# Forward pass of a two-layer mixed transformer block over eight sequences

A Trainium2 kernel in raw Bass, and a series of changes to it. Each change is traced through the code, then its result is given.

The sync engine loads weights into five `RAW` slots, and the Pool engine (for two late slots the scalar and vector engines) splits each into a high and a low float32r part in `WH` and `WL`. The tensor engine fills PSUM banks for projections (`pj`), scores, turned probabilities (`tp`), attention values (`pv`) and outputs (`ou`), and the scalar and vector engines drain them into SBUF operands and the residual `X`. The `ffn`, `l0x` and `l1a` stages run through `halves`, which overlaps the projections of one half-batch with the later steps of the half before. Every hand-over is a counted semaphore: tables such as `PJ`, `OU`, `SC` and `PV` give each stage its starting count, so a wait for a number names one particular fill or drain. Several buffers share bytes through `FSF`, `MF` and the closed `ExitStack` groups, and the same counts keep those uses apart.

## The inputs

The reference program's inputs, by name, type and shape:

~~~text
x: float32 [8, 128, 512]
ctx_4096: float32 [8, 128, 512]
fside_Bx32xSxS2_0: float32 [8, 32, 128, 128]
mask_BxSxS2_bk0: bool [8, 128, 128]
L0_attn_up_w: float32 [128, 512]
L0_attn_gate_w: float32 [128, 512]
L0_attn_local_point: float32 [128]
L0_attn_local_approx_output: float32 [512, 128]
L0_attn_fuse_weight: float32 [512, 128, 6]
L0_attn_discount_factor: float32 [6]
L0_attn_ffn_gate_w: float32 [1248, 512]
L0_attn_ffn_up_w: float32 [1248, 512]
L0_attn_ffn_down_w: float32 [512, 1248]
L0_xattn_Wq: float32 [512, 4096]
L0_xattn_Wk: float32 [512, 4096]
L0_xattn_Wv: float32 [512, 4096]
L0_xattn_Wo: float32 [4096, 512]
L0_ffn_W_org: float32 [512, 512]
L0_ffn_lora_down: float32 [8, 512, 64]
L0_ffn_lora_up: float32 [8, 64, 512]
L0_ffn_lora_keys: float32 [8, 128]
L0_ffn_Wq: float32 [128, 512]
L1_attn_qkv_w: float32 [12288, 512]
L1_attn_out_w: float32 [512, 4096]
L1_attn_gate_w: float32 [4096, 512]
L1_attn_norm_w: float32 [4096]
L1_xattn_Wq: float32 [512, 512]
L1_xattn_Wk: float32 [512, 128]
L1_xattn_Wv: float32 [512, 128]
L1_xattn_Wo: float32 [512, 512]
L1_ffn_weight_q3: int8 [8192, 12]
L1_ffn_weight_norm: float32 [8192, 1]
L1_ffn_bias: float32 [512]
~~~

## The kernel

This version passes the check below. Parts that the changes do not touch are left out, as marked.

~~~python
import numpy as np
import concourse.bass as bass
from concourse import mybir
from contextlib import ExitStack
FP32 = mybir.dt.float32
F32R = mybir.dt.float32r
I32 = mybir.dt.int32
U8 = mybir.dt.uint8
ACT = mybir.ActivationFunctionType
ALU = mybir.AluOpType
AX = mybir.AxisListType
P = 128
B, S, D = 8, 128, 512
T = B * S
KC = D // P
HALF = T // 2
HB = B // 2
NSLOT, PIECE = 5, 1024
TAYLOR = 7
FG = 5
FPAD = FG * 256
HG = 16
E, R = 8, 64
KVH, GQ, HD = 8, 4, 16
EPS = 1e-5
MASKED = 1e30
PJ_PER = dict(ln=B, taylor=4, ffn=FG * 8, l0x=HG * 16, l0f=8, l1a=HG * 20, l1xv=4, l1x=4 * KC, l1f=4)
PJ_ORDER = ["ln0", "taylor", "ffn", "ln1", "l0x", "ln2", "l0f", "ln3", "l1a", "ln4", "l1xv", "l1x", "l1f", "ln5"]
OU_PER = dict(taylor=B, ffn=FG * B, l0x=HG * B, l0f=2 * B, l1a=HG * B, l1x=B, l1f=B)
OU_ORDER = ["taylor", "ffn", "l0x", "l0f", "l1a", "l1x", "l1f"]
CONSTS_IN = ["identity", "local_point", "discount", "bias", "lora_keys", "lora_wq", "expert_rows", "norm_w",
             "one", "block_mask", "q3", "q3_norm"]
FFN_STEPS = [("F", 0), ("F", 1), ("O", 0), ("F", 2), ("O", 1), ("F", 3), ("O", 2), ("O", 3)]
# ... lines 34 to 38 left out
def halves(engine, groups, half):
    last = groups - 1
    half((0, 0), None)
    with engine.Fori(0, last) as i:
        half((i, 1), (i, 0))
        half((i + 1, 0), (i, 1))
    half((last, 1), (last, 0))
    half(None, (last, 1))
# ... lines 47 to 57 left out
PJ = starts(PJ_ORDER, PJ_PER)
HI = starts(PJ_ORDER, {k: v if k in ("ln", "l1x", "l1f") else 2 if k == "l1xv" else 0 for k, v in PJ_PER.items()})
OU = starts(OU_ORDER, OU_PER)
SC = dict(l0x=0, l1a=HG * B, l1x=2 * HG * B)
PV = dict(l0x=0, l1a=HG * B, l1x=2 * HG * B)
TP = dict(l0x=0, l1x=HG * B)
SLOT = dict(
# ... lines 65 to 73 left out
def build(nc, a):
    ctx = ExitStack()
    with ctx:
        def sb(name, shape, dt=FP32):
            return ctx.enter_context(nc.sbuf_tensor(name, shape, dt))
        def psum(name):
            return ctx.enter_context(nc.psum_tensor(name, [P, 512], FP32))
        def sem(name):
            return ctx.enter_context(nc.semaphore(name))
        RAW = sb("raw", [P, NSLOT, PIECE])
        WH = sb("w_hi", [P, NSLOT, PIECE], F32R)
        WL = sb("w_lo", [P, NSLOT, PIECE], F32R)
        X = sb("x", [P, B, D])
        XTH = sb("xt_hi", [P, KC, T], F32R)
        XTL = sb("xt_lo", [P, KC, T], F32R)
        with ExitStack() as shared:
            Y = shared.enter_context(nc.sbuf_tensor("y", [P, B, D], FP32))
            SQ = shared.enter_context(nc.sbuf_tensor("sumsq", [P, B, 256], FP32))
            G = shared.enter_context(nc.sbuf_tensor("gate", [P, 2, 512], FP32))
            F = shared.enter_context(nc.sbuf_tensor("silu", [P, 2, 512], FP32))
        CH = sb("ctx_hi", [P, KC, T], F32R)
        CL = sb("ctx_lo", [P, KC, T], F32R)
        NA = 3840
        with ExitStack() as shared:
            QK = shared.enter_context(nc.sbuf_tensor("queries_keys", [P, 4, 512], FP32))
            VT = shared.enter_context(nc.sbuf_tensor("values", [P, HB, 256], FP32))
            TA = shared.enter_context(nc.sbuf_tensor("probs_turned", [P, 2, 256], FP32))
        AH = sb("act_hi", [P, NA], F32R)
        AL = sb("act_lo", [P, NA], F32R)
        with ExitStack() as shared:
            FS = shared.enter_context(nc.sbuf_tensor("side", [P, 2, HB, 2, S], FP32))
        KXH = sb("keys_hi", [P, 2, 512], F32R)
        KXL = sb("keys_lo", [P, 2, 512], F32R)
        with ExitStack() as shared:
            M = shared.enter_context(nc.sbuf_tensor("mask_bias", [P, B, S], FP32))
            MI = shared.enter_context(nc.sbuf_tensor("mask_int", [P, B, S // 4], I32))
            QI = shared.enter_context(nc.sbuf_tensor("q3_int", [P, 4, 64, 3], I32))
        VP = sb("values_padded", [P, 2, PIECE], F32R)
        PR = sb("probs", [P, 2, 512])
        DT = sb("decay", [P, 256])
        IDN = sb("identity", [P, P])
        BIAS = sb("bias", [P, D])
        Q3 = sb("q3_packed", [P, 4, 16 * 3], I32)
        QN = sb("q3_norm", [P, 4, 16])
        QT = sb("q3_tmp", [P, 4, 64], I32)
        QU = sb("q3_tmp2", [P, 4, 64], I32)
        QN2 = sb("q3_norm2", [P, 64])
        ST = sb("bn_stats", [P, B, 6])
        MV = sb("bn_mean_var", [P, B, 2])
        VE = sb("var_eps", [P, B])
        SD = sb("std", [P, B])
        RS = sb("rstd", [P, B])
        LP = sb("local_point", [P, 1])
        DC = sb("discount", [P, 6])
        CE = sb("coef_exp", [P, 6])
        MX = sb("row_max", [P, 4, 4])
        NM = sb("neg_max", [P, 4, 4])
        SU = sb("row_sum", [P, 4, 2])
        SM = sb("row_sum_min", [P, 2])
        RC = sb("row_recip", [P, 8])
        KEYS = sb("lora_keys", [P, E])
        LQ = sb("lora_wq", [P, KC, P])
        SEL = sb("expert_rows", [E, KC, P])
        XM = sb("x_sum", [P, KC, B])
        XM2 = sb("x_sum_lo", [P, KC, B])
        XM3 = sb("x_sum_all", [P, KC, B])
        LQT = sb("lora_q", [P, B])
        LS = sb("lora_exp", [B, E])
        LSM = sb("lora_stats", [B, 4])
        LCO = sb("lora_coef", [B, E])
        LCT = sb("lora_coef_t", [E, B])
        LCR = sb("lora_coef_rows", [P, KC, B])
        NW = sb("norm_w", [P, 2 * HG])
        ONE = sb("one", [P, 1])
        BM = sb("block_mask", [P, GQ])
        SS = sb("mean_sq", [P, B])
        SSD = sb("mean_sq_std", [P, B])
        YR = sb("y_scale", [P, B])
# ... lines 152 to 170 left out
        tp_full, pt_hi, tp_done = sem("tp_full"), sem("pt_hi"), sem("tp_done")
        pv_full, ct_hi, pv_done = sem("pv_full"), sem("ct_hi"), sem("pv_done")
        ce_ready, ta_d, ta_k, ta_t, ta_hi, ta_lo = (sem(n) for n in
            ("ce_ready", "ta_d", "ta_k", "ta_t", "ta_hi", "ta_lo"))
        ff_sg, ff_hi, ff_lo = (sem(n) for n in ("ff_sg", "ff_hi", "ff_lo"))
        m_ready, fm_ready = sem("m_ready"), [sem("fm_ready0"), sem("fm_ready1")]
        sx_nm, sx_exp, sx_sm, sx_rc, sx_pn = (sem(n) for n in ("sx_nm", "sx_exp", "sx_sm", "sx_rc", "sx_pn"))
        lf_sum, lf_pe, lf_v, lf_a, lf_hi, lf_lo = (sem(n) for n in
            ("lf_sum", "lf_pe", "lf_v", "lf_a", "lf_hi", "lf_lo"))
        y_zero, la_sg, la_sq, la_sqa, la_gfhi, la_gflo = (
            sem(n) for n in ("y_zero", "la_sg", "la_sq", "la_sqa", "la_gfhi", "la_gflo"))
        la_ss, la_v, la_a, la_y = sem("la_ss"), sem("la_v"), sem("la_a"), sem("la_y")
        pads_zero, pad_ready, on_done, lx_pn = (sem(n) for n in ("pads_zero", "pad_ready", "on_done", "lx_pn"))
        kr_full, kr_hi, kr_lo, kx_ready, lx_max, lx_nm, lx_exp, lx_rc, lx_on = (sem(n) for n in
            ("kr_full", "kr_hi", "kr_lo", "kx_ready", "lx_max", "lx_nm", "lx_exp", "lx_rc", "lx_on"))
        dq, w_deq, bias_added = sem("dq"), sem("w_deq"), sem("bias_added")
        def f32(ap):
            return ap.bitcast(FP32)
        def wslot(t, s, cols):
            return t[:, s, :].rearrange("p (c n) -> p c n", n=cols)
# ... lines 191 to 194 left out
        def tile_b(t):
            return t[:, 3584:3840]
        def grp(t, m):
            return t[:, m * 512:(m + 1) * 512]
# ... lines 199 to 203 left out
        SUMS = SU[:, :, :].rearrange("p a b -> p (a b)")
        PADS = [(WH[:, 4, :], WL[:, 4, :]), (VP[:, 0, :], VP[:, 1, :])]
        FSF = FS[:, :, :, :, :].rearrange("p a b h s -> p (a b h s)")
        TY = [FSF[:, n * 512:(n + 1) * 512] for n in range(4)]
        MF = M[:, :, :].rearrange("p b s -> p (b s)")
        GT = [FSF[:, 0:256], FSF[:, 256:512]]
        SQT = [FSF[:, 512:768], FSF[:, 768:1024]]
        HF = [MF[:, 0:512], MF[:, 512:1024]]
        SG = PR[:, 0, :]
# ... lines 213 to 218 left out
        def nth(base, i, per, j):
            return i * per + (base + j), (base + j) % 2
# ... lines 221 to 223 left out
        CONSTS = [IDN[:], LP[:], DC[:], BIAS[:], KEYS[:], LQ[:], SEL[:], NW[:], ONE[:], BM[:], Q3[:], QN[:]]
        @block.sync
        def _(sp):
            def load(s, k, src):
                if not isinstance(k, int) or k > 0:
                    sp.wait_ge(w_ready[s], k)
                sp.dma_start(RAW[:, s, :], src).then_inc(w_in[s], 16)
            def load_ctx(n, c):
                if n or c >= 2:
                    sp.wait_ge(c_ready, KC * n + max(c - 1, 0))
                sp.dma_start(FSF[:, (c % 2) * T:(c % 2 + 1) * T], a["ctx_t"][c]).then_inc(c_in[c % 2], 16)
            for n in range(2):
                sp.dma_start(X[:, n * HB:(n + 1) * HB, :],
                             a["x"][n * HB:(n + 1) * HB].rearrange("b p d -> p b d")).then_inc(x_in, 16)
            for dst, name in zip(CONSTS, CONSTS_IN):
                sp.dma_start(dst, a[name]).then_inc(consts_in, 16)
            for s in range(NSLOT):
                load(s, 0, a["taylor_w"][s])
            sp.dma_start(MI[:], a["mask"]).then_inc(mask_in, 16)
            for s in range(3):
                load(s, SLOT["ffn"][s], a["ffn_w"][0, s])
            sp.wait_ge(ta_lo, 2 * TAYLOR)
            load_ctx(0, 0)
            load_ctx(0, 1)
# ... lines 248 to 251 left out
            load_ctx(0, 3)
            sp.wait_ge(c_ready, KC)
            with sp.Fori(0, HG) as i:
                for s in range(4):
                    load(s, i + SLOT["l0x"][s], a["l0x_w"][bass.ds(i, 1), s].rearrange("a p n -> (a p) n"))
                for hf in range(2):
                    sp.wait_ge(sx_nm, i * B + (hf + 1) * HB)
                    sp.dma_start(FS[:, hf].rearrange("p b h s -> p (b h s)"),
                                 a["side"][bass.ds(i, 1), hf].rearrange("a p n -> (a p) n")).then_inc(fs_in[hf], 16)
            for s in range(NSLOT):
                load(s, SLOT["l0f"][s], a["l0f_w"][s])
            load(0, SLOT["l0f_up"], a["l0f_w"][NSLOT])
            with sp.Fori(0, HG) as i:
                for s in range(NSLOT):
                    load(s, i + SLOT["l1a"][s], a["l1a_w"][bass.ds(i, 1), s].rearrange("a p n -> (a p) n"))
                sp.wait_ge(sc_done, i * B + 2 + SC["l1a"])
                sp.dma_start(DT[:], a["decay"][bass.ds(i, 1)].rearrange("a p n -> (a p) n")).then_inc(dt_in, 16)
            for s in range(NSLOT):
                load(s, SLOT["l1x"][s], a["l1x_w"][s])
            sp.wait_ge(la_gflo, HG * B)
            for c in range(KC):
                load_ctx(1, c)
            for s in range(2):
                load(2 + s, SLOT["l1x_o"][s], a["l1x_w"][NSLOT + s])
            for b in range(B):
                sp.wait_ge(x_done, OU["l1f"] + b + 1)
                sp.dma_start(a["out"][b], X[:, b, :]).then_inc(out_done, 16)
            sp.wait_ge(out_done, 16 * B)
        @block.gpsimd
        def _(pool):
            def hold(*waits):
                for s, v in waits:
                    pool.wait_ge(s, v)
                pool.sem_inc(passed, 1)
            def split(s, k, free=None):
                pool.wait_ge(w_in[s], k * 16 + 16)
                hold(*([free] if free else []))
                pool.tensor_tensor(WH[:, s, :], RAW[:, s, :], ONE[:].broadcast_to((P, PIECE)), ALU.mult).then_inc(w_hi[s], 1)
                pool.wait_ge(w_hi[s], k + 1)
                pool.tensor_tensor(WL[:, s, :], RAW[:, s, :], f32(WH[:, s, :]), ALU.subtract).then_inc(w_ready[s], 1)
            def split_ctx(n):
                for c in range(KC):
                    src = FSF[:, (c % 2) * T:(c % 2 + 1) * T]
                    pool.wait_ge(c_in[c % 2], 16 * (2 * n + c // 2 + 1))
                    pool.tensor_tensor(CH[:, c, :], src, ONE[:].broadcast_to((P, T)), ALU.mult).then_inc(c_hi, 1)
                    pool.wait_ge(c_hi, KC * n + c + 1)
                    pool.tensor_tensor(CL[:, c, :], src, f32(CH[:, c, :]), ALU.subtract).then_inc(c_ready, 1)
            pool.wait_ge(consts_in, 16 * len(CONSTS))
            for s in range(NSLOT):
# ... lines 301 to 309 left out
            with pool.Fori(0, HG) as i:
                for s, ahead in enumerate((6, 4, 0)):
                    split(s, i + SLOT["l0x"][s], (pj_full, i * 16 + (PJ["l0x"] - ahead)))
                for hf in range(2):
                    pool.wait_ge(fs_in[hf], i * 16 + 16)
                    for h in range(2):
                        pool.tensor_tensor(FS[:, hf, :, h, :], FS[:, hf, :, h, :], M[:, hf * HB:(hf + 1) * HB, :],
                                           ALU.add).then_inc(fm_ready[hf], 1)
                split(3, i + SLOT["l0x"][3], (ou_full, i * B + OU["l0x"]))
            split(0, SLOT["l0f"][0], (pj_full, PJ["l0x"] + HG * 16 - 6))
# ... lines 320 to 323 left out
            split(0, SLOT["l0f_up"], (ou_full, OU["l0f"] + B))
            pool.memset(Y[:], 0.0).then_inc(y_zero, 1)
            pool.memset(SQ[:], 0.0).then_inc(y_zero, 1)
            pool.wait_ge(ou_full, OU["l0f"] + 2 * B)
            with pool.Fori(0, HG) as i:
# ... lines 329 to 344 left out
            def pair(i, first, last):
                def pad_values(bb):
                    hold((pv_full, i * 16 + (PV["l1x"] + 8 * bb - 8)))
                    for t, pad in zip((AH, AL), PADS[bb % 2]):
                        src = f32(t[:, bass.ds(i * 256 + (V1 + bb * P), P)]).rearrange("p (k w) -> p k w", w=HD)
                        pool.tensor_tensor(pad.rearrange("p (k w) -> p k w", w=P)[:, :, 0:HD], src,
                                           ONE[:].unsqueeze(2).broadcast_to((P, KVH, HD)), ALU.mult).then_inc(pad_ready, 1)
                def block_keys(n, part):
                    t, kx = ((CH, KXH), (CL, KXL))[part]
# ... lines 354 to 377 left out
        def _(pe):
# ... lines 379 to 389 left out
            def layer_norm(l):
                for b in range(B):
                    n = PJ[f"ln{l}"] + b
                    pe.wait_ge(ln_x, B * l + b + 1)
                    pj_free(n)
                    for c in range(KC):
                        last = pe.transpose(pj[n % 2][:, c * P:(c + 1) * P], PR[:, b % 2, c * P:(c + 1) * P], IDN[:])
                    last.then_inc(pj_full, 1)
# ... lines 398 to 405 left out
            XT, C, W, A = (XTH, XTL), (CH, CL), (WH, WL), (AH, AL)
# ... lines 407 to 553 left out
            def l1a_half(now, before):
                for kind, n in L1A_STEPS:
                    if kind in "FS" and now:
                        i, hf = now
                    elif kind in "VO" and before:
                        i, hf = before
                        t = i * B + (hf * HB + n)
                    else:
                        continue
                    if kind == "F" and n < 6:
                        s = (0, 1, 3)[n // 2]
                        if hf == 0 and n % 2 == 0:
                            ready(s, i + SLOT["l1a"][s])
                        project(nth(PJ["l1a"], i, 20, hf * 10 + n), wcols(s, n % 2), wide(XT, hf))
                    elif kind == "F":
                        if hf == 0 and n == 6:
                            ready(2, i + SLOT["l1a"][2])
                        project(nth(PJ["l1a"], i, 20, hf * 10 + n), rows(XT, hf * HB + n - 6), wcols(2, 0, 256, 256), 256)
                    elif kind == "S":
                        pe.wait_ge(pj_done, i * 20 + (PJ["l1a"] + hf * 10 + 4))
                        pe.wait_ge(sc_done, i * B + (SC["l1a"] + hf * HB + 2))
                        for j in range(HB):
                            for h in range(2):
                                last = pe.matmul(score(j)[:, h * S:(h + 1) * S], heads_of(1, h, j), heads_of(0, h, j),
                                                 start=True, stop=True)
                            last.then_inc(sc_full, 1)
                    elif kind == "V":
                        if n == 0:
                            pe.wait_ge(pj_done, i * 20 + (PJ["l1a"] + hf * 10 + 10))
                        pe.wait_ge(sc_done, t + (SC["l1a"] + 3))
                        pe.wait_ge(pv_done, t + (PV["l1a"] + 1))
                        for h in range(2):
                            last = pe.matmul(pv[:, h * S:(h + 1) * S], VT[:, n, h * S:(h + 1) * S],
                                             part(PR, n)[:, h * S:(h + 1) * S], start=True, stop=True)
                        last.then_inc(pv_full, 1)
                    else:
                        m, bank = nth(OU["l1a"], i, B, hf * HB + n)
                        if hf == 0 and n == 0:
                            ready(4, i + SLOT["l1a"][4])
                        pe.wait_ge(la_gflo, t + 1)
                        ou_free(m)
                        for h in range(2):
                            last = mm3(ou[bank][:], both(A, lambda t: tile_b(t)[:, h * S:(h + 1) * S]),
                                       wcols(4, 0, 512, 512)(h), h == 0, h == 1)
                        last.then_inc(ou_full, 1)
# ... lines 599 to 630 left out
            def pair(i, first, last):
# ... lines 632 to 653 left out
                def values(m):
# ... lines 655 to 662 left out
                    mm3(out[:], tuple(t[:, 112 * k:112 * k + P] for t in PADS[bb % 2]),
                        both(A, lambda t: t[:, PT1 + bank * 512:PT1 + (bank + 1) * 512]),
                        k == 0, k == 7).then_inc(pv_full, 1)
                def output(bb):
                    pe.wait_ge(on_done, i * 2 + (2 + bb))
# ... lines 668 to 677 left out
                for m in range(16):
# ... lines 679 to 685 left out
                    if m == 11:
                        if first:
                            pe.wait_ge(w_ready[3], SLOT["l1x_o"][1] + 1)
                        output(0)
                    if m >= 9 and m % 2 and not last:
# ... lines 691 to 711 left out
        def _(act):
            def hi(fill, dst, src, scale=1.0):
                act.wait_ge(pj_full, fill[0] + 1)
                act.activation(dst, src, ACT.Copy, scale=scale).then_inc(pj_hi, 1)
            def layer_norm(l):
                act.wait_ge(ln_var, l + 1)
                act.activation(SD[:], VE[:], ACT.Sqrt).then_inc(ln_std, 1)
                for b in range(B):
                    n, bank = nth(PJ[f"ln{l}"], 0, 0, b)
                    hi((n, bank), XTH[:, :, b * S:(b + 1) * S], pj[bank][:].rearrange("p (c s) -> p c s", c=KC))
            act.sem_inc(lx_exp, 2)
            act.sem_inc(la_sq, 1)
            act.wait_ge(consts_in, 16 * len(CONSTS))
            act.activation(CE[:], DC[:], ACT.Exp, scale=-1.0).then_inc(ce_ready, 1)
            layer_norm(0)
            for hf in range(2):
                for m in range(TAYLOR):
                    if hf:
                        act.wait_ge(*((ta_used, m + 1) if m < TAYLOR - 1 else (ou_full, OU["taylor"] + HB)))
                    act.wait_ge(ta_t, hf * TAYLOR + m + 1)
                    act.activation(grp(AH, m), TY[3 * (m % 2)], ACT.Copy,
                                   scale=CE[:, m - 1:m] if m else 1.0).then_inc(ta_hi, 1)
            def ffn_half(now, before):
                for kind, f in FFN_STEPS:
                    if kind == "F" and now:
# ... lines 737 to 741 left out
                            act.wait_ge(pj_done, n)
                            act.activation(SG, pj[bank][:], ACT.Sigmoid).then_inc(ff_sg, 1)
                        else:
                            act.wait_ge(pj_done, n + 1)
                            if j == 0:
                                act.wait_ge(ou_full, i * B + (OU["ffn"] + hf * HB - HB))
                            act.activation(grp(AH, 2 * hf + j), HF[j], ACT.Copy).then_inc(ff_hi, 1)
            halves(act, FG, ffn_half)
            layer_norm(1)
            act.wait_ge(pj_done, PJ["l0x"])
            def l0x_half(now, before):
                for kind, n in L0X_STEPS:
                    if kind in "FS" and now:
                        i, hf = now
                    elif kind in "TV" and before:
                        i, hf = before
                        t = i * B + (hf * HB + n)
                    else:
                        continue
                    def exps(j):
                        act.wait_ge(sx_nm, i * B + (hf * HB + j + 9))
                        for h in range(2):
                            p = part(PR, j)[:, h * S:(h + 1) * S]
                            last = act.activation(p, p, ACT.Exp, bias=NM[:, j, h:h + 1], accum_out=SU[:, j, h:h + 1])
                        last.then_inc(sx_exp, 1)
                    if kind == "F":
                        fill = nth(PJ["l0x"], i, 16, hf * 8 + n)
                        bank = pj[fill[1]]
                        act.wait_ge(pj_full, fill[0] + 1)
                        if n < 4:
                            act.activation(QK[:, n, :], bank[:], ACT.Copy, scale=S ** -0.5 if n < 2 else 1.0).then_inc(pj_done, 1)
                        else:
                            act.activation(VT[:, n - 4, :], bank[:, 0:256], ACT.Copy).then_inc(pj_done, 1)
                        if n in (6, 7):
                            exps(n - 4)
                    elif kind == "S":
                        exps(0)
                        exps(1)
                    elif kind == "T":
                        act.wait_ge(tp_full, t + 1)
                        act.activation(TA[:, n % 2, :], turned_probs(n), ACT.Copy).then_inc(tp_done, 1)
                    else:
                        act.wait_ge(pv_full, t + 1)
                        act.wait_ge(ou_full, t + OU["l0x"])
                        act.activation(tile_b(AH), pv[:, 0:256], ACT.Copy).then_inc(ct_hi, 1)
            halves(act, HG, l0x_half)
            layer_norm(2)
# ... lines 789 to 791 left out
            for hf in range(2):
                if hf:
                    act.wait_ge(ou_full, OU["l0f"] + B + HB)
                for e in range(KC):
                    n, bank = nth(PJ["l0f"], 0, 0, hf * 4 + e)
                    act.wait_ge(pj_done, n + 1)
                    act.activation(grp(AH, e), TY[bank], ACT.Copy).then_inc(lf_hi, 1)
            layer_norm(3)
            act.wait_ge(y_zero, 2)
            def l1a_half(now, before):
                for kind, n in L1A_STEPS:
                    if kind in "FS" and now:
                        i, hf = now
                    elif kind == "V" and before:
                        i, hf = before
                        t = i * B + (hf * HB + n)
                    else:
                        continue
                    if kind == "F":
                        m, bank = nth(PJ["l1a"], i, 20, hf * 10 + n)
                        act.wait_ge(pj_full, m + 1)
                        if n in (4, 5):
                            act.wait_ge(pv_done, i * B + (PV["l1a"] + hf * HB + 1))
                            act.activation(G[:, n - 4, :], pj[bank][:], ACT.Sigmoid).then_inc(la_sg, 1)
                        else:
                            x = n if n < 4 else n - 2
                            w = 512 if n < 4 else 256
                            act.activation(F[:, x % 2, 0:w], pj[bank][:, 0:w], ACT.Sigmoid).then_inc(la_sg, 1)
                    elif kind == "V":
                        bank = n % 2
                        act.wait_ge(pv_full, t + (PV["l1a"] + 1))
                        act.wait_ge(la_sqa, t + 1)
                        act.activation(SQT[bank], pv[:, 0:256], ACT.Square).then_inc(la_sq, 1)
                        act.wait_ge(pv_done, t + (PV["l1a"] + 2))
                        act.wait_ge(ou_full, t + OU["l1a"])
                        act.activation(tile_b(AH), GT[bank], ACT.Copy).then_inc(la_gfhi, 1)
            halves(act, HG, l1a_half)
            act.wait_ge(la_v, 1)
            act.activation(SSD[:], SS[:], ACT.Sqrt).then_inc(la_a, 1)
            layer_norm(4)
            for hf in range(2):
                if hf:
                    for f in range(2):
                        fill = nth(PJ["l1xv"], 0, 0, 2 + f)
                        hi(fill, AH[:, V1 + f * HALF:V1 + (f + 1) * HALF], pj[fill[1]][:])
                act.wait_ge(kr_full, hf + 1)
                for m, bank in enumerate(key_banks[hf]):
                    act.activation(CH[:, m, hf * HALF:(hf + 1) * HALF], bank[:], ACT.Copy).then_inc(kr_hi, 1)
            for s in range(2, 4):
                act.wait_ge(w_in[s], (SLOT["l1x_o"][s - 2] + 1) * 16)
                act.activation(WH[:, s, :], RAW[:, s, :], ACT.Copy).then_inc(w_hi[s], 1)
            def pair(i, first, last):
                def queries(f):
# ... lines 845 to 855 left out
                def heads(bb):
                    act.wait_ge(pv_full, i * 16 + (PV["l1x"] + 8 * bb + 8))
                    act.wait_ge(ou_full, i * 2 + (OU["l1x"] + bb))
                    act.activation(AH[:, ON1:ON1 + 512], (pv, ou[1])[bb % 2][:], ACT.Copy).then_inc(lx_on, 1)
                if first:
                    for c in range(KC):
                        queries(c)
                    exps(0)
                for m in range(16):
# ... lines 865 to 871 left out
                    act.wait_ge(tp_full, n + 1)
                    act.wait_ge(pv_full, i * 16 + (PV["l1x"] + m - 1))
                    act.activation(AH[:, PT1 + bank * 512:PT1 + (bank + 1) * 512], tp[:], ACT.Copy).then_inc(pt_hi, 1)
                    if m == 1 and not first:
# ... lines 876 to 886 left out
        def _(dve):
            def lo(fill, hi_at, dst, src, hi_part, scale=None):
                dve.wait_ge(pj_hi, hi_at + 1)
                if scale is None:
                    dve.tensor_tensor(dst, src, f32(hi_part), ALU.subtract).then_inc(pj_done, 1)
                else:
                    dve.scalar_tensor_tensor(dst, src, scale, f32(hi_part), ALU.mult, ALU.subtract).then_inc(pj_done, 1)
            def add_output(n, bank, dst):
                dve.wait_ge(ou_full, n + 1)
                dve.tensor_tensor(dst, dst, ou[bank][:], ALU.add).then_inc(x_done, 1)
# ... lines 897 to 902 left out
            def layer_norm(l):
                if l == 4:
                    dve.wait_ge(la_y, B)
                elif l:
                    dve.wait_ge(x_done, OU[{1: "l0x", 2: "l0f", 3: "l1a", 5: "l1f"}[l]])
                if l in (0, 4):
                    for b in range(B):
                        dve.bn_stats(ST[:, b, :], X[:, b, :]).then_inc(ln_stat, 1)
                dve.wait_ge(ln_stat, B * (l + 1))
                for b in range(B):
                    last = dve.bn_aggr(MV[:, b, :], ST[:, b, :])
                last.then_inc(ln_aggr, 1)
                dve.wait_ge(ln_aggr, l + 1)
                dve.tensor_scalar(VE[:], MV[:, :, 1], EPS, None, ALU.add).then_inc(ln_var, 1)
                dve.wait_ge(ln_std, l + 1)
                dve.reciprocal(RS[:], SD[:]).then_inc(ln_rstd, 1)
                dve.wait_ge(ln_rstd, l + 1)
                def turned(b):
                    n, bank = nth(PJ[f"ln{l}"], 0, 0, b)
                    at = (slice(None), slice(None), slice(b * S, (b + 1) * S))
                    lo((n, bank), HI[f"ln{l}"] + b, XTL[at], pj[bank][:].rearrange("p (c s) -> p c s", c=KC), XTH[at])
                for b in range(B):
                    if b >= 2:
                        dve.wait_ge(pj_full, PJ[f"ln{l}"] + b - 1)
                    dve.tensor_scalar(PR[:, b % 2, :], X[:, b, :], MV[:, b, 0:1], RS[:, b:b + 1],
                                      ALU.subtract, ALU.mult).then_inc(ln_x, 1)
                    if b >= 2:
                        turned(b - 2)
                turned(B - 2)
                turned(B - 1)
            def dequantise():
# ... lines 934 to 938 left out
                SHR, SHL, AND, OR = ALU.logical_shift_right, ALU.logical_shift_left, ALU.bitwise_and, ALU.bitwise_or
# ... lines 940 to 1011 left out
            def ffn_half(now, before):
# ... lines 1013 to 1016 left out
                for kind, f in FFN_STEPS:
                    if kind == "F" and now:
# ... lines 1019 to 1027 left out
                        else:
                            dve.wait_ge(pj_full, n + 1)
                            dve.wait_ge(pj_done, n)
                            dve.tensor_tensor(HF[j], HF[j], pj[bank][:], ALU.mult).then_inc(pj_done, 1)
                    if kind == "O" and before:
                        if now and f == 2:
# ... lines 1034 to 1041 left out
            dve.tensor_scalar(MF, MI[:].bitcast(U8).rearrange("p b s -> p (b s)"), -1.0, MASKED,
                              ALU.add, ALU.mult).then_inc(m_ready, 1)
            layer_norm(1)
            def l0x_half(now, before):
                def biased_max(i, hf, j):
                    t = i * B + (hf * HB + j)
                    dve.wait_ge(fm_ready[hf], i * 2 + 2)
                    dve.wait_ge(sc_full, i * B + (hf * HB + 2 * (j // 2) + 2))
                    dve.sem_inc(dve_gate, 1)
                    for h in range(2):
                        last = dve.tensor_tensor_reduce(
                            out=part(PR, j)[:, h * S:(h + 1) * S], in0=score(j)[:, h * S:(h + 1) * S],
                            in1=FS[:, hf, j, h, :], scale=1.0, scalar=-3e38, op0=ALU.add, op1=ALU.max,
                            accum_out=MX[:, j, h:h + 1])
                    last.then_inc(sc_done, 1)
                    dve.wait_ge(sc_done, t + 3)
                    dve.tensor_scalar(NM[:, j, 0:2], MX[:, j, 0:2], -1.0, MASKED / 10,
                                      ALU.mult, ALU.min).then_inc(sx_nm, 1)
                def normalise(i, hf, j):
                    t = i * B + (hf * HB + j)
                    dve.wait_ge(sx_exp, t + 1)
                    dve.tensor_scalar(SM[:], SU[:, j, :], 1e-30, None, ALU.max).then_inc(sx_sm, 1)
                    dve.wait_ge(sx_sm, t + 1)
                    dve.reciprocal(RC[:, 0:2], SM[:]).then_inc(sx_rc, 1)
                    dve.wait_ge(sx_rc, t + 1)
                    p = part(PR, j).rearrange("p (h s) -> p h s", h=2)
                    dve.tensor_tensor(p, p, RC[:, 0:2].unsqueeze(2).broadcast_to((P, 2, S)), ALU.mult).then_inc(sx_pn, 1)
                for kind, n in L0X_STEPS:
                    if kind in "FS" and now:
                        i, hf = now
                    elif kind in "TVO" and before:
                        i, hf = before
                        t = i * B + (hf * HB + n)
                    else:
                        continue
                    if kind == "F":
                        if n in (5, 6):
                            biased_max(i, hf, n - 3)
                    elif kind == "S":
                        biased_max(i, hf, 0)
                        biased_max(i, hf, 1)
                        normalise(i, hf, 0)
                    elif kind == "T":
                        if n + 1 < HB:
                            normalise(i, hf, n + 1)
                    elif kind == "V":
                        dve.wait_ge(ct_hi, t + 1)
                        dve.tensor_tensor(tile_b(AL), pv[:, 0:256], f32(tile_b(AH)), ALU.subtract).then_inc(pv_done, 1)
                    else:
                        m, bank = nth(OU["l0x"], i, B, hf * HB + n)
                        (add_last if isinstance(i, int) and i == HG - 1 else add_output_b)(m, bank, hf * HB + n)
            halves(dve, HG, l0x_half)
            dve.wait_ge(pj_done, PJ["ln2"])
            layer_norm(2)
            dve.wait_ge(pj_done, PJ["ln2"] + B)
            for dst, t in ((XM, XTH), (XM2, XTL)):
                dve.tensor_reduce(dst[:].rearrange("p c b -> p (c b)"),
                                  f32(t[:]).rearrange("p c (b s) -> p (c b) s", b=B), axis=AX.X, op=ALU.add).then_inc(lf_sum, 1)
            dve.wait_ge(lf_sum, 2)
            dve.tensor_tensor(XM3[:], XM[:], XM2[:], ALU.add).then_inc(lf_sum, 1)
            for b in range(B):
                n, bank = nth(OU["l0f"], 0, 0, b)
                add_output(n, bank, X[:, b, :])
            dve.wait_ge(lf_pe, 1)
            dve.tensor_scalar(LQT[:], sc[0][:, 0:B], 1.0 / S, None, ALU.mult).then_inc(lf_v, 1)
            dve.wait_ge(lf_pe, 2)
            dve.tensor_reduce(LSM[:, 0:1], sc[1][0:B, 0:E], axis=AX.X, op=ALU.max).then_inc(lf_v, 1)
            dve.wait_ge(lf_v, 2)
            dve.tensor_scalar(LSM[:, 1:2], LSM[:, 0:1], -P ** -0.5, None, ALU.mult).then_inc(lf_v, 1)
            dve.wait_ge(lf_a, 1)
            dve.reciprocal(LSM[:, 3:4], LSM[:, 2:3]).then_inc(lf_v, 1)
            dve.wait_ge(lf_v, 4)
            dve.tensor_scalar(LCO[:], LS[:], LSM[:, 3:4], None, ALU.mult).then_inc(lf_v, 1)
            dve.wait_ge(lf_pe, 3)
            dve.tensor_copy(LCT[:], sc[0][0:E, 0:B]).then_inc(lf_v, 1)
# ... lines 1117 to 1119 left out
            for hf in range(2):
                for e in range(KC):
                    n, bank = nth(PJ["l0f"], 0, 0, hf * 4 + e)
                    dve.wait_ge(pj_full, n + 1)
                    dve.tensor_tensor(TY[bank].rearrange("p (b s) -> p b s", b=HB),
                                      pj[bank][:].rearrange("p (b s) -> p b s", b=HB),
                                      LCR[:, e, hf * HB:(hf + 1) * HB].unsqueeze(2).broadcast_to((P, HB, S)),
                                      ALU.mult).then_inc(pj_done, 1)
                    dve.wait_ge(lf_hi, hf * 4 + e + 1)
                    dve.tensor_tensor(grp(AL, e), TY[bank], f32(grp(AH, e)), ALU.subtract).then_inc(lf_lo, 1)
                for b in range(HB):
                    n, bank = nth(OU["l0f"], 0, 0, B + hf * HB + b)
                    add_last(n, bank, hf * HB + b)
            layer_norm(3)
            dve.wait_ge(y_zero, 2)
            def l1a_half(now, before):
                def decayed(i, hf, j):
                    t = i * B + (hf * HB + j)
                    if hf == 0 and j == 0:
                        dve.wait_ge(dt_in, i * 16 + 16)
                    dve.wait_ge(sc_full, i * B + (SC["l1a"] + hf * HB + 2 * (j // 2) + 2))
                    dve.tensor_tensor(part(PR, j), score(j), DT[:], ALU.mult).then_inc(sc_done, 1)
                for kind, n in L1A_STEPS:
                    if kind in "FS" and now:
                        i, hf = now
                    elif kind in "VO" and before:
                        i, hf = before
                        t = i * B + (hf * HB + n)
                    else:
                        continue
                    if kind == "F":
                        m, bank = nth(PJ["l1a"], i, 20, hf * 10 + n)
                        dve.wait_ge(la_sg, m + (1 - PJ["l1a"]))
                        if n in (4, 5):
                            g = G[:, n - 4, :]
                            dve.tensor_scalar(g, g, NW[:, bass.ds(i * 2 + (n - 4), 1)], None, ALU.mult).then_inc(pj_done, 1)
                        else:
                            x = n if n < 4 else n - 2
                            dst = QK[:, n, :] if n < 4 else VT[:, n - 6, :]
                            w = dst.shape[1]
                            dve.tensor_tensor(dst, F[:, x % 2, 0:w], pj[bank][:, 0:w], ALU.mult).then_inc(pj_done, 1)
                        if n in (6, 7):
                            decayed(i, hf, n - 4)
                    elif kind == "S":
                        decayed(i, hf, 0)
                        decayed(i, hf, 1)
                    elif kind == "V":
                        bank, b = n % 2, hf * HB + n
                        dve.wait_ge(la_sq, t + 2)
                        dve.tensor_tensor(GT[bank].rearrange("p (h s) -> p h s", h=2),
                                          pv[:, 0:256].rearrange("p (h s) -> p h s", h=2),
                                          G[:, :, n * S:(n + 1) * S], ALU.mult).then_inc(pv_done, 1)
                        dve.tensor_tensor(SQ[:, b, :], SQ[:, b, :], SQT[bank], ALU.add).then_inc(la_sqa, 1)
                        dve.wait_ge(la_gfhi, t + 1)
                        dve.tensor_tensor(tile_b(AL), GT[bank], f32(tile_b(AH)), ALU.subtract).then_inc(la_gflo, 1)
                    else:
                        m, bank = nth(OU["l1a"], i, B, hf * HB + n)
                        add_output(m, bank, Y[:, hf * HB + n, :])
            halves(dve, HG, l1a_half)
            dve.wait_ge(la_ss, 1)
            dve.tensor_scalar(SS[:], tp[:, 0:B], 1.0 / (2 * HG * P), EPS, ALU.mult, ALU.add).then_inc(la_v, 1)
            dve.wait_ge(la_a, 1)
            dve.reciprocal(YR[:], SSD[:]).then_inc(la_v, 1)
            dve.wait_ge(la_v, 2)
            for b in range(B):
                dve.scalar_tensor_tensor(X[:, b, :], Y[:, b, :], YR[:, b:b + 1], X[:, b, :],
                                         ALU.mult, ALU.add).then_inc(la_y, 1)
            layer_norm(4)
            for hf in range(2):
# ... lines 1189 to 1192 left out
            for hf in range(2):
# ... lines 1194 to 1199 left out
                for m, bank in enumerate(key_banks[hf]):
                    dve.wait_ge(kr_hi, hf * KC + m + 1)
                    dve.tensor_tensor(CL[:, m, at], bank[:], f32(CH[:, m, at]), ALU.subtract).then_inc(kr_lo, 1)
            for s in range(2, 4):
                dve.wait_ge(w_hi[s], SLOT["l1x_o"][s - 2] + 1)
                dve.tensor_tensor(WL[:, s, :], RAW[:, s, :], f32(WH[:, s, :]), ALU.subtract).then_inc(w_ready[s], 1)
            def pair(i, first, last):
                def queries(f):
                    fill = nth(PJ["l1x"], i, KC, f)
                    lo(fill, i * KC + (HI["l1x"] + f), q1(AL, f % KC), pj[fill[1]][:, 0:256], q1(AH, f % KC))
                def row_max(m):
# ... lines 1211 to 1214 left out
                    dve.wait_ge(lx_max, i * 16 + (m + 1))
                    dve.tensor_scalar(NM[:, bank, :], MX[:, bank, :], -HD ** -0.5, None, ALU.mult).then_inc(lx_nm, 1)
                def row_recip(m):
                    dve.wait_ge(lx_exp, i * 16 + (m + 3))
                    at = slice(m % 2 * GQ, (m % 2 + 1) * GQ)
                    dve.reciprocal(RC[:, at], SUMS[:, at]).then_inc(lx_rc, 1)
                def turned_lo(m):
                    n, bank = nth(0, i, 16, m)
                    dve.wait_ge(pt_hi, n + 1)
                    at = slice(PT1 + bank * 512, PT1 + (bank + 1) * 512)
                    dve.tensor_tensor(AL[:, at], tp[:], f32(AH[:, at]), ALU.subtract).then_inc(tp_done, 1)
                def heads(bb):
                    dve.wait_ge(lx_on, i * 2 + (bb + 1))
                    at = slice(ON1, ON1 + 512)
                    dve.tensor_tensor(AL[:, at], (pv, ou[1])[bb % 2][:], f32(AH[:, at]), ALU.subtract).then_inc(on_done, 1)
                def add(bb):
                    n = i * 2 + (OU["l1x"] + bb)
                    rows = X[:, bass.ds(i * 2 + bb, 1), :].rearrange("p a d -> p (a d)")
# ... lines 1233 to 1272 left out
def arr(a):
    return np.ascontiguousarray(a)
def blocks(w):
    return w.reshape(-1, P, w.shape[-1]).transpose(1, 0, 2)
def kernel(**inputs):
# ... lines 1278 to 1289 left out
    def in_cols(w):
        return w.reshape(-1, 256, KC, P).transpose(0, 3, 2, 1).reshape(-1, P, PIECE)
    def out_rows(w):
        return w.reshape(-1, 2, P, 512).transpose(0, 2, 1, 3).reshape(-1, P, PIECE)
# ... lines 1294 to 1331 left out
    for name, v in arrays.items():
        v = arr(v)
        sent["in_" + name] = v
        aps[name] = nc.dram_tensor("in_" + name, v.shape, mybir.dt.from_np(v.dtype), kind="ExternalInput").ap()
    aps["out"] = nc.dram_tensor("out_x", (B, S, D), FP32, kind="ExternalOutput").ap()
# ... lines 1337 to 1340 left out
~~~

## The check

Each version is built for the chip and then run in the instruction-level simulator with its race detector on. The run must end, and the outputs must be finite and agree with the reference within bounds. A version can fail by a data race (a PSUM bank conflict among them), a semaphore race, a deadlock, NaN or inf, wrong values, a read of memory that it has not written, or a refusal by the build. The simulator fills memory that was never written with NaN and refuses most reads of bytes that still belong to an earlier tile.

## Change 1, to the kernel above

~~~diff
--- before.py
+++ after.py
@@ -748,7 +748,6 @@
                             act.activation(grp(AH, 2 * hf + j), HF[j], ACT.Copy).then_inc(ff_hi, 1)
             halves(act, FG, ffn_half)
             layer_norm(1)
-            act.wait_ge(pj_done, PJ["l0x"])
             def l0x_half(now, before):
                 for kind, n in L0X_STEPS:
                     if kind in "FS" and now:
~~~

The change removes the scalar engine's `act.wait_ge(pj_done, PJ["l0x"])` between `layer_norm(1)` and `l0x_half`. Two things are to be checked: whether the vector engine's last `pj_done` increments of `layer_norm(1)` are ordered before the scalar engine's first one in `l0x_half`, and whether every `pj` bank and `XTL` slice is finished with or written before the `l0x` projections use it.

`PJ` numbers the projection fills: `ln1` has 52 to 59, `l0x` starts at 60, and `nth` puts fill n in bank n % 2. The vector engine's last step of `layer_norm(1)`, `turned(7)`, reads fill 59 in bank 1 and raises `pj_done` to 60. It waits for the scalar engine's `hi`; the scalar engine does not wait for it. In `l0x_half`, F step 0 then does `act.wait_ge(pj_full, fill[0] + 1)`, which is 61, copies bank 0 into `QK` and raises `pj_done`. Fill 60 reuses the bank of fill 58, so it needs only 59 drains. Nothing puts `turned(7)` before that copy's increment.

Fill 61 goes into bank 1, so the tensor engine has to wait for `pj_done` at 60, meaning that fill 59 is drained. From 59, either `turned(7)` or the copy of fill 60 makes 60. When the copy comes first, the wait can pass while the vector engine is still reading bank 1 for the last slice of `XTL`, and the matmul overwrites that bank. The count no longer names one drain, which is a semaphore race.

Verdict: it fails with a semaphore race.

Result: the version failed with a semaphore race.

~~~text
SemaphoreRace: Activation (I-5528) increments semaphore 137:pj_done from 60 to 61 and is not ordered after PE (I-1757)'s wait for it >= 60, which can be met by DVE (I-7157) (incremented it to 60) and also by this update: on hardware the wait may pass after either.
~~~

## Change 2, to the kernel above

This one passes the check and is taken as given; a later change starts from it.

~~~diff
--- before.py
+++ after.py
@@ -177,8 +177,8 @@
         sx_nm, sx_exp, sx_sm, sx_rc, sx_pn = (sem(n) for n in ("sx_nm", "sx_exp", "sx_sm", "sx_rc", "sx_pn"))
         lf_sum, lf_pe, lf_v, lf_a, lf_hi, lf_lo = (sem(n) for n in
             ("lf_sum", "lf_pe", "lf_v", "lf_a", "lf_hi", "lf_lo"))
-        y_zero, la_sg, la_sq, la_sqa, la_gfhi, la_gflo = (
-            sem(n) for n in ("y_zero", "la_sg", "la_sq", "la_sqa", "la_gfhi", "la_gflo"))
+        y_zero, la_sg, la_gt, la_sqa, la_gfhi, la_gflo = (
+            sem(n) for n in ("y_zero", "la_sg", "la_gt", "la_sqa", "la_gfhi", "la_gflo"))
         la_ss, la_v, la_a, la_y = sem("la_ss"), sem("la_v"), sem("la_a"), sem("la_y")
         pads_zero, pad_ready, on_done, lx_pn = (sem(n) for n in ("pads_zero", "pad_ready", "on_done", "lx_pn"))
         kr_full, kr_hi, kr_lo, kx_ready, lx_max, lx_nm, lx_exp, lx_rc, lx_on = (sem(n) for n in
@@ -269,6 +269,7 @@
             for s in range(NSLOT):
                 load(s, SLOT["l1x"][s], a["l1x_w"][s])
             sp.wait_ge(la_gflo, HG * B)
+            sp.wait_ge(la_sqa, HG * B + 2)
             for c in range(KC):
                 load_ctx(1, c)
             for s in range(2):
@@ -720,7 +721,6 @@
                     n, bank = nth(PJ[f"ln{l}"], 0, 0, b)
                     hi((n, bank), XTH[:, :, b * S:(b + 1) * S], pj[bank][:].rearrange("p (c s) -> p c s", c=KC))
             act.sem_inc(lx_exp, 2)
-            act.sem_inc(la_sq, 1)
             act.wait_ge(consts_in, 16 * len(CONSTS))
             act.activation(CE[:], DC[:], ACT.Exp, scale=-1.0).then_inc(ce_ready, 1)
             layer_norm(0)
@@ -811,7 +811,8 @@
                         m, bank = nth(PJ["l1a"], i, 20, hf * 10 + n)
                         act.wait_ge(pj_full, m + 1)
                         if n in (4, 5):
-                            act.wait_ge(pv_done, i * B + (PV["l1a"] + hf * HB + 1))
+                            if not isinstance(i, int) or i or hf:
+                                act.wait_ge(la_gt, i * B + hf * HB)
                             act.activation(G[:, n - 4, :], pj[bank][:], ACT.Sigmoid).then_inc(la_sg, 1)
                         else:
                             x = n if n < 4 else n - 2
@@ -819,12 +820,11 @@
                             act.activation(F[:, x % 2, 0:w], pj[bank][:, 0:w], ACT.Sigmoid).then_inc(la_sg, 1)
                     elif kind == "V":
                         bank = n % 2
-                        act.wait_ge(pv_full, t + (PV["l1a"] + 1))
-                        act.wait_ge(la_sqa, t + 1)
-                        act.activation(SQT[bank], pv[:, 0:256], ACT.Square).then_inc(la_sq, 1)
-                        act.wait_ge(pv_done, t + (PV["l1a"] + 2))
+                        act.wait_ge(la_gt, t + 1)
                         act.wait_ge(ou_full, t + OU["l1a"])
                         act.activation(tile_b(AH), GT[bank], ACT.Copy).then_inc(la_gfhi, 1)
+                        act.wait_ge(la_sqa, t + 1)
+                        act.activation(SQT[bank], pv[:, 0:256], ACT.Square).then_inc(pv_done, 1)
             halves(act, HG, l1a_half)
             act.wait_ge(la_v, 1)
             act.activation(SSD[:], SS[:], ACT.Sqrt).then_inc(la_a, 1)
@@ -1165,13 +1165,14 @@
                         decayed(i, hf, 1)
                     elif kind == "V":
                         bank, b = n % 2, hf * HB + n
-                        dve.wait_ge(la_sq, t + 2)
+                        dve.wait_ge(pv_full, t + (PV["l1a"] + 1))
                         dve.tensor_tensor(GT[bank].rearrange("p (h s) -> p h s", h=2),
                                           pv[:, 0:256].rearrange("p (h s) -> p h s", h=2),
-                                          G[:, :, n * S:(n + 1) * S], ALU.mult).then_inc(pv_done, 1)
-                        dve.tensor_tensor(SQ[:, b, :], SQ[:, b, :], SQT[bank], ALU.add).then_inc(la_sqa, 1)
+                                          G[:, :, n * S:(n + 1) * S], ALU.mult).then_inc(la_gt, 1)
                         dve.wait_ge(la_gfhi, t + 1)
                         dve.tensor_tensor(tile_b(AL), GT[bank], f32(tile_b(AH)), ALU.subtract).then_inc(la_gflo, 1)
+                        dve.wait_ge(pv_done, t + (PV["l1a"] + 2))
+                        dve.tensor_tensor(SQ[:, b, :], SQ[:, b, :], SQT[bank], ALU.add).then_inc(la_sqa, 1)
                     else:
                         m, bank = nth(OU["l1a"], i, B, hf * HB + n)
                         add_output(m, bank, Y[:, hf * HB + n, :])
~~~

## Change 3, on top of change 2

~~~diff
--- before.py
+++ after.py
@@ -269,7 +269,6 @@
             for s in range(NSLOT):
                 load(s, SLOT["l1x"][s], a["l1x_w"][s])
             sp.wait_ge(la_gflo, HG * B)
-            sp.wait_ge(la_sqa, HG * B + 2)
             for c in range(KC):
                 load_ctx(1, c)
             for s in range(2):
@@ -798,6 +797,7 @@
                     act.activation(grp(AH, e), TY[bank], ACT.Copy).then_inc(lf_hi, 1)
             layer_norm(3)
             act.wait_ge(y_zero, 2)
+            act.wait_ge(pv_done, PV["l1a"] + 1)
             def l1a_half(now, before):
                 for kind, n in L1A_STEPS:
                     if kind in "FS" and now:
~~~

The change removes the sync engine's `la_sqa` wait before `load_ctx(1, c)` and adds a scalar-engine `pv_done` wait before `l1a_half`. Two things are to be checked: whether all `pv_done` increments of `l0x_half` are ordered before those of `l1a_half`, and whether the last accesses to `SQT` are complete before `load_ctx` writes the same bytes of `FSF`.

The V steps of `l0x_half` raise `pv_done` 16 × 8 = 128 times, which with its starting one makes 129. The added `act.wait_ge(pv_done, PV["l1a"] + 1)` asks for 129 before the scalar engine issues its first square, so the increments of the two loops stay apart.

`SQT[1]` is `FSF[:, 768:1024]`, and `load_ctx(1, 0)` writes `FSF[:, 0:1024]`. In V step t = 127 the vector engine subtracts into `tile_b(AL)` and raises `la_gflo` to 128. Only afterwards does it wait for `pv_done` at 127 + 130 = 257, given by that step's square, and add `SQT[1]` into `SQ[:, 7, :]`.

The sync engine passes `sp.wait_ge(la_gflo, HG * B)` at that same 128. Its next wait, `c_ready` at 4, was already met at the earlier `sp.wait_ge(c_ready, KC)`. Nothing between that wait and the load waits for the add, so the load can overwrite `SQT[1]` before the add has read it. The last square's write lies in the same window; the add follows that square and is the final access the load collides with.

Verdict: it fails with a data race.

Result: the version failed with a data race.

~~~text
RaceCondition: Single-core race (core 0)
WRITE(side) without proper synchronization with prior op READ(side) which is DVE instruction #2562, but this WRITE is only synchronized with DVE instructions through #2561. The current op is SDMA packets on HWDGE queue of SP (qSPDynamicHW) engines 0,1,2,3,4,5,6,7,8,9,10,11,12,13,14,15 (#242 on engine 0).
Prior Instruction I-8048 : DVE TensorTensor wait:S[pv_done]>=257 out=[dt.float32@sumsq_set+1792:[[2048, 128], [1, 256]]] in=[dt.float32@sumsq_set+1792:[[2048, 128], [1, 256]], dt.float32@side_set+768:[[2048, 128], [1, 256]]] op=AluOpType.add  update:S[la_sqa]++1
[cut]
~~~

## Change 4, to the kernel above

~~~diff
--- before.py
+++ after.py
@@ -1091,7 +1091,6 @@
                         m, bank = nth(OU["l0x"], i, B, hf * HB + n)
                         (add_last if isinstance(i, int) and i == HG - 1 else add_output_b)(m, bank, hf * HB + n)
             halves(dve, HG, l0x_half)
-            dve.wait_ge(pj_done, PJ["ln2"])
             layer_norm(2)
             dve.wait_ge(pj_done, PJ["ln2"] + B)
             for dst, t in ((XM, XTH), (XM2, XTL)):
~~~

The change removes the vector engine's `dve.wait_ge(pj_done, PJ["ln2"])` between the `l0x_half` loop and `layer_norm(2)`. Two things are to be checked: whether the scalar engine's last `pj_done` increments in `l0x_half` are ordered before the vector engine's first one in `layer_norm(2)`, and whether all `l0x` accesses to `PR` are complete before `layer_norm(2)` writes it.

All 16 × 16 = 256 `pj_done` increments of `l0x_half` come from the scalar engine's copies into `QK` and `VT`, taking the count from 60 to 316. The vector engine's first increment in `layer_norm(2)` is in `turned(0)`, where `lo` does `dve.wait_ge(pj_hi, hi_at + 1)`. `HI["ln2"]` is 16, so it waits for 17, the scalar engine's `hi` of fill 316. That `hi` stands after the whole `l0x_half` loop on an engine whose queue the Trainium skill's page "PSUM — Partial Sum Buffer" calls strict FIFO. The copies up to fill 315 are thus ahead of it, and the count reaches 316 before the vector engine adds to it.

`PR` is last read in `l0x_half` by the transposes of t = 127. The scalar engine's T step waits for `tp_full` at 128 and writes the `TA` that the `pv` product uses; its V step then raises `ct_hi` to 128. The vector engine waits for that `ct_hi`, and `layer_norm(2)` further waits for `x_done` at 176, all 128 `l0x` outputs. Its writes to `PR` come after both.

Verdict: it passes the check.

Result: the version passed the check.
